# A change to a kernel

A Trainium2 kernel in raw Bass. Each change is traced through the code before it is run; then its result is given, and at the end why.

## The inputs

From the reference program:

~~~python
kernel_name = 'mk_flamingo_gated_d1_seqx_r4_7100e9'
~~~

The reference program's inputs, by name, type and shape:

~~~text
x: float32 [32, 112, 256]
ctx_1024: float32 [32, 375, 256]
g_xattn: float32 [1]
g_ffn: float32 [1]
L0_xattn_wq: float32 [256, 256]
L0_xattn_bq: float32 [256]
L0_xattn_wk: float32 [256, 256]
L0_xattn_bk: float32 [256]
L0_xattn_wv: float32 [256, 256]
L0_xattn_bv: float32 [256]
L0_xattn_wo: float32 [256, 256]
L0_xattn_bo: float32 [256]
L0_ffn_router_w: float32 [256, 8]
L0_ffn_w1: float32 [256, 1024]
L0_ffn_b1: float32 [1024]
L0_ffn_w2: float32 [1024, 256]
L0_ffn_b2: float32 [256]
~~~

## The kernel

This version passes the check below. Parts that the changes do not touch are left out, as marked.

~~~python
from contextlib import ExitStack
import concourse.bass as bass
from concourse import mybir
F32 = mybir.dt.float32
F32R = mybir.dt.float32r
ALU = mybir.AluOpType
ACT = mybir.ActivationFunctionType
AX = mybir.AxisListType
NB, SQ, D = 32, 112, 256
SK = 375
SKP = SK + 1
NH, DH = 16, 16
NPAIR = NH // 2
FF, NE = 1024, 8
GB = 2
NG = NB // GB
TOK = GB * SQ
DC = D // 128
FC = FF // 128
KC, KN = 3, SK // 3
SCALE = float(DH) ** -0.5
EPS = 1e-5
LAG = 4
LAST_PAIR = NB - GB
RING = 4
VW = DH + 1
HR = 3
W_PART = 512
def stages(text):
    out = []
    for word in text.split():
        word, _, late = word.replace("-", "+-").partition("+")
        name, _, i = word.partition(".")
        out.append((name, int(i or 0), int(late or 0)))
    return out
ORDER = [stages(text) for text in (
    """st.5+1 dh.0+2 s.11+1 n2+1 dn.0+2 st.6+1 wo+1 x2n+2 st.7+1 s.12+1 st.8+1 dh.1+2 st.9+1 dn.1+2 kd.0+1
       x2t s.13+1 st.10+1 s.14+1 kd.1+1 ql+1 k.0 k.1 s.15+1 st.11+1 lo.0 rt pv.0+1 pv.1+1 xn rx rw.0 rw.1
       pv.2+1 mt cl+1 pv.3+1 rw.2 rw.3 s.0 up.0 m s.1 up.1 s.2 up.2 lo.1 s.3 au+1 up.3 s.4 up.4 lo.2 s.5
       kd.0 up.5 s.6 lo.3 lo.4 up.6 s.7 xl n1 ct s.8 up.7 s.9 v.2+1 ct-1 st.0 s.10 st.1 kd.1 s.11 rw.4 v.0
       s.12 lo.5 xt s.13 v.1 cl st.2 s.14 st.3 v.2 lo.6 rw.5 st.4 s.15 ol+1 rw.6 q.0 st.5 s.0-1 st.6 q.1""",
    """mt st.7+1 s.1 st.8+1 s.2 k.0 st.9+1 st.10+1 s.3 k.1 st.11+1 pv.0+1 pv.1+1 pv.2+1 l1-1 pv.3+1 m s.4
       au+1 rw.7+1 s.5 st.0 v.0 n2+1 s.6 st.1 s.7 v.1 st.2 st.3 s.8 s.9 n1 wo+1 st.4 s.10 qs+1 lo.7+1 xb+2""")]
SPECIAL = {k: stages(text) for k, text in (
    (-3, """"""),
    (-2, """zp zq zr ld.3 zi wk ld.2 zh cx wq l1 xn tg ld.1 wv k.0 k.1 xt ct v.0 bo ka.0 ld.0 l1-2 q.0 ld.5 q.1
       xn-2 xt-2 ld.4 ld.6 v.1 w.0 v.2"""),
    (-1, """k.0 l1-3 ct v.0 wl xn-3 lw.0 k.1 q.0-1"""),
    (0, """s.0 s.1 cl+3 q.1 s.2 zy v.1+1 s.3 s.4 s.5 on+1 s.6 v.2+1 s.7 s.8 k.0 s.9 s.10 k.1 s.11 ld.7 qs+2 v.0
       s.12 ct xl s.13 v.1 w.1 s.14 s.15 kd.1+2 ql+1 v.2 cl+2 s.0-1"""),
    (1, """mt zo s.1 s.2 kd.0+2 v.0 zv s.3 s.4 v.1 kd.1+2 ct s.5 xt-1 s.6 st.0 xb+2 on+1 st.1 s.7 cl+2 wr k.0
       st.2 s.8 qs+1 lw.1 s.9 st.3 k.1 st.4 kd.0+1 s.10 q.0-1 cl+1 st.5 s.11 m q.1-1 s.12 st.6 w.2 lw.2 pv.0
       ct-1 s.13 st.7 s.14 st.8 s.15 v.2"""),
    (2, """mt pv.1+1 on+1 s.0 s.1 pv.2+1 s.2 s.3 st.9+1 st.10+1 s.4 s.5 kd.1+2 ql+1 st.11+1 s.6 cl+1 st.0 s.7
       st.1 s.8 st.2 s.9 pv.3+1 w.3 au+1 s.10 s.11 st.3 v.0 s.12 st.4 s.13 v.1 st.5 s.14 st.6 s.15 k.0 w.4
       s.0-1"""),
    (3, """mt kd.1+2 s.1 m+1 st.7+1 k.1+1 lw.3 st.8+1 v.2+1 st.9+1 kd.0+2 s.2 s.3 n1+1 xl+1 pv.0+1 st.10+1
       st.11+1 s.4 pv.1+1 w.5 st.0 st.1 s.5 s.6 pv.2+1 pv.3+1 n2+1 ct au+1 lw.4 st.2 s.7 s.8 k.0 st.3 st.4
       cl+1 on+1 n1 k.1 st.5 w.6 s.9 s.10 st.6 pv.0 qs+1 wo+1 s.11 n2 m lw.5 v.0 wo st.7 s.12 st.8 pv.1 s.13
       st.9 x2n+1 v.1 s.14 kd.0+1 s.15 st.10 kd.1+1 lw.6 v.2 st.11 x2t-1 s.0-1 pv.2 pv.3 w.7"""),
    (4, """mt lo.0 l1 s.1 up.0 s.2 up.1 rt lo.1 lo.2 ql+1 s.3 up.2 au+1 s.4 up.3 lo.3 up.4 s.5 s.6 k.0 lo.4 k.1
       s.7 s.8 lw.7 kd.0+1 n1 up.5 up.6 ct s.9 up.7 kd.1+1 s.10 v.0 st.0 xn s.11 st.1 n2 s.12 v.1 st.2 lo.5
       s.13 rx st.3 s.14 xt xb+3 st.4 xl pv.0 m s.15 st.5 st.6 s.0-1 q.0 q.1 lo.6"""),
    (5, """mt cl+2 st.7+1 s.1 st.8+1 k.0 s.2 rw.0+1 lo.7+1 st.9+1 st.10+1 rw.1+1 l1-1 rw.2+1 rw.3+1 k.1 s.3 ct
       st.11+1 kd.0+1 kd.1+1 cl+1 pv.1+1 pv.2+1 pv.3+1 s.4 au+1 v.2+1 s.5 st.0 st.1 s.6 v.0 m s.7 st.2 s.8
       st.3 rw.4+1 wo+1 st.4 qs+1 n1 rw.5+1 rw.6+1 s.9 xb+2 v.1 rw.7+1 s.10"""),
    (32, """st.5+1 s.11+1 n2+1 pv.0+1 st.6+1 s.12+1 st.7+1 s.13+1 wo+1 s.14+1 st.8+1 st.9+1 s.15+1 x2n+2 dh.0+2
       mt pv.1+1 pv.2+1 x2t st.10+1 st.11+1 dn.0+2 rt st.0 st.1 rx dh.1+2 st.2 rw.0 rw.1 rw.2 rw.3 st.3 au+1
       rw.4 pv.3+1 st.4 st.5 dn.1+2 st.6 rw.5 st.7 pv.0 rw.6 rw.7 lo.0 st.8 st.9 pv.1 st.10 st.11 n1 up.0
       lo.1 up.1 m pv.2 ol+1 lo.2 pv.3 n2"""),
    (33, """au+1 up.2+1 lo.3+1 up.3+1 lo.4+1 n1 up.4+1 lo.5+1 wo+1 n2 up.5+1 wo up.6+1 up.7+1 x2n+1 dh.0+1 ol
       dh.1+1"""),
    (34, """x2t dn.0+2 lo.6+2 rt dn.1+2 lo.7+2 rx rw.0 up.0 up.1 lo.0 rw.1 lo.1 lo.2 up.2 up.3 lo.3 rw.2 rw.3
       rw.4 up.4 up.5 lo.4 lo.5 up.6 lo.6 ol-1 rw.5 rw.6 up.7 lo.7 dh.0 rw.7 dh.1 dn.0 dn.1"""),
    (35, """"""),
)}
FIRST, LAST = -3, NB + LAG - 1
BATCH = {"k": 2, "v": 2, "q": GB, "wo": -2, "up": -LAG, "dh": -LAG, "dn": -LAG}
def order_of(k):
    return SPECIAL.get(k, ORDER[k % GB])
def bank_plan():
    plan, last, kept = {}, 1, {}
    for k in range(FIRST, LAST + 1):
        for stage in order_of(k):
            op, i, late = stage
            if op not in BATCH or not 0 <= k - late + BATCH[op] < NB:
                continue
            if op == "dn":
                plan[k, stage] = kept.pop(i)
            else:
                last = 1 - (next(iter(kept.values())) if len(kept) == 1 else last)
                plan[k, stage] = last
                if op == "dh":
                    kept[i] = last
    return plan
BANKS = bank_plan()
class At:
    def __init__(self, it, k):
        self.it, self.k = it, k
        self.j = k % GB
        self.ring = k % RING
        self.par = k % 2
        self.gpar = (k // GB) % 2
        self.gquad = (k // GB) % 4
        self.order = order_of(k)
        self.exists = not isinstance(it, int) or 0 <= k < NB
    def shift(self, d):
        return At(self.it, self.k + d)
    def count(self, per, off=0):
        return self.it * (8 * per) + self.k * per + off
    def group(self, per=1, off=0):
        return self.it * (8 // GB * per) + (self.k // GB) * per + off
def past(value):
    return not isinstance(value, int) or value > 0
def held(engine, passed, *waits):
    for s, v in waits:
        if past(v):
            engine.wait_ge(s, v)
            engine.sem_inc(passed, 1)
def build(nc, x, ctxT, g_xattn, g_ffn, wq, bq, wk, bk, wv, bv, wo, bo, wr, w1, b1, w2, b2, out):
    with ExitStack() as ctx:
        def sb(name, shape, dt=F32):
            return ctx.enter_context(nc.sbuf_tensor(name, shape, dt))
        def ps(name):
            return ctx.enter_context(nc.psum_tensor(name, [128, 512], F32))
        def sem(name):
            return ctx.enter_context(nc.semaphore(name))
        WQ = [sb("WQ_HI", [128, DC, D], F32R), sb("WQ_LO", [128, DC, D], F32R)]
        WK = [sb("WK_HI", [128, DC, D], F32R), sb("WK_LO", [128, DC, D], F32R)]
        WV = [sb("WV_HI", [128, DC, D], F32R), sb("WV_LO", [128, DC, D], F32R)]
        WO = sb("WO", [128, DC, D])
        WR = sb("WR", [128, DC, NE])
# ... lines 133 to 135 left out
        BQ = sb("BQ", [128, DC])
        BK = sb("BK", [128, DC])
        B1 = sb("B1", [128, FC])
        BV = sb("BV", [KN, D])
        BO = sb("BO", [SQ, D])
        B2 = sb("B2", [SQ, D])
        GATE = sb("GATE", [128, 2])
        TG = sb("TG", [128, 2])
        IDENT = sb("IDENT", [128, 128])
        MHALF = sb("MHALF", [SQ, GB])
        X = sb("X", [SQ, 4, GB, D])
        CTRAW = sb("CTRAW", [128, DC, SK])
        CT = [sb("CT_HI", [128, 2, DC, SKP], F32R), sb("CT_LO", [128, 2, DC, SKP], F32R)]
# ... lines 149 to 152 left out
        XN = sb("XN", [SQ, GB, D])
        XT = [sb("XT_HI", [128, DC, TOK], F32R), sb("XT_LO", [128, DC, TOK], F32R)]
        QHI = sb("QHI", [128, DC, TOK], F32R)
        QLO = sb("QLO", [128, DC, TOK], F32R)
        QS = sb("QS", [128, 2, 2, NPAIR, TOK], F32R)
        KHI = sb("KHI", [128, DC, SKP], F32R)
        KLO = sb("KLO", [128, DC, SKP], F32R)
        KS = sb("KS", [128, RING, NPAIR, SKP], F32R)
        VA = sb("VA", [KN, RING, KC, NH, VW])
        NEGM = sb("NEGM", [SQ, 2, NH])
        MHI = sb("MHI", [NH, SQ], F32R)
        MLO = sb("MLO", [NH, SQ], F32R)
        PROBS = sb("PROBS", [128, KC * NH * SQ])
        AU = sb("AU", [128, 4 * SQ])
        RINV = sb("RINV", [SQ, 4, 4])
        AN = sb("AN", [SQ, 4, 4, DH])
        ANT = sb("ANT", [128, DC, SQ])
        X1 = sb("X1", [SQ, 2, GB, D])
        BST2 = sb("BST2", [SQ, GB, 6])
        MV2 = sb("MV2", [SQ, 2, GB, 2])
        VE2 = sb("VE2", [SQ, GB])
        RSTD2 = sb("RSTD2", [SQ, GB])
        HG = sb("HG", [128, HR, TOK])
        HT = [sb("HT_HI", [128, FC, TOK], F32R), sb("HT_LO", [128, FC, TOK], F32R)]
        LG = sb("LG", [SQ, GB, NE])
        SORTED = sb("SORTED", [SQ, GB, NE])
        DIFF = sb("DIFF", [SQ, GB, NE])
        ER = sb("ER", [SQ, GB, NE])
        ZR = sb("ZR", [SQ, 4, GB])
        PR = sb("PR", [SQ, GB, 2])
        WN = sb("WN", [SQ, GB, 2])
        WS = sb("WS", [SQ, GB])
        WT = sb("WT", [SQ, GB])
        QD = nc.dram_tensor("q_parts", (2, 2, 64, DC * TOK), F32, kind="Internal").ap()
        S_BANK = [ps("S0"), ps("S1")]
        T_BANK = [ps("T0"), ps("T1")]
        P_BANK = [ps("P0"), ps("P1")]
        OT = ps("OT")
        TR = ps("TR")
        sp_passed = sem("sp_passed")
        dve_passed = sem("dve_passed")
        pool_passed = sem("pool_passed")
# ... lines 195 to 206 left out
        x_loaded = [sem("x_loaded0"), sem("x_loaded1")]
        ct_loaded = sem("ct_loaded")
        ct_hi_done = sem("ct_hi_done")
        ct_lo_done = sem("ct_lo_done")
        pads_zeroed = sem("pads_zeroed")
        qs_low_zeroed = sem("qs_low_zeroed")
# ... lines 213 to 286 left out
        dn_ready = sem("dn_ready")
        y_done = sem("y_done")
        out_stored = sem("out_stored")
        QS_LOADS = 3 * 2
        N_PROJ = 1 + 2
        N_REST = 1 + 2 + 1 + 4
        TURNED = TR[:, 0:DC * TOK].rearrange("p (c n) -> p c n", c=DC)
        B2W = XN[:, 0, :]
        PT = PROBS[:, :].rearrange("p (k n) -> p k n", k=KC)
        def raw(first, chunks, width):
            return PROBS[:, first:first + chunks * width].rearrange("p (c n) -> p c n", c=chunks)
        THIRD = NH * SQ
        WK_IN, WV_IN, WQ_IN = raw(0, DC, D), raw(THIRD, DC, D), raw(2 * THIRD, DC, D)
        W_IN = HG[:, :, :].rearrange("p r n -> p (r n)")[:, 0:W_PART]
        def w_part(i):
            if i < 4:
                c, n = i % 2, slice(W_PART * (i // 2), W_PART * (i // 2 + 1))
                return w1[c * 128:(c + 1) * 128, n], W_IN, W1[0][:, c, n], W1[1][:, c, n]
            c = slice(2 * (i - 4), 2 * (i - 3))
            return (w2[c.start * 128:c.stop * 128].rearrange("(c p) n -> p c n", p=128),
                    W_IN.rearrange("p (c n) -> p c n", c=2), W2[0][:, c, :], W2[1][:, c, :])
        def head(h):
            return 2 * NPAIR // DC * (h // 2 % DC) + 2 * (h // 2 // DC) + h % 2
        def move_k(engine, b, high):
            for p in (0, 2, 1, 3):
                slots = KS[32 if high else 0:96 if high else 32, b.ring, DC * p:DC * (p + 1), :]
                part = (KHI if high else KLO)[32 * p:32 * p + 32, :, :].rearrange("p c n -> p (c n)").bitcast(F32)
                if high:
                    part = part.unsqueeze(1).to_broadcast([32, 2, DC * SKP])
                engine.dma_start(slots.rearrange("p c n -> p (c n)").bitcast(F32),
                                 part).then_inc(khi_moved if high else klo_moved, 16)
        SPLIT = {"wk": (WK_IN, WK, wk_loaded, wk_split), "wq": (WQ_IN, WQ, wq_loaded, wq_split),
                 "wv": (WV_IN, WV, wv_loaded, wv_split)}
        LOW_ON_DVE = ("wk", "wq")
        block = ctx.enter_context(nc.Block())
        def run(engine, step):
            for k in range(FIRST, LAST + 1):
                step(At(0, k))
        @block.sync
        def _(sp):
            def load(dst, src, loaded):
                sp.dma_start(dst, src).then_inc(loaded, 16)
            def at(first, n):
                return slice(first, first + n) if isinstance(first, int) else bass.ds(sp.snap(first), n)
            def stack_q(g):
                for hh in range(2):
                    for first, step, part in ((DH * hh, 1, 0), (32 + 2 * DH * hh, 2, 0), (33 + 2 * DH * hh, 2, 1)):
                        sp.dma_start(QS[first:first + step * DH:step, g.gpar, hh, :, :].rearrange(
                                         "r (p c) n -> r p (c n)", c=DC).bitcast(F32),
                                     QD[part, hh].rearrange("(p r) n -> r p n", p=4)).then_inc(qs_loaded, 16)
            def step(now):
                for op, i, late in now.order:
                    b = now.shift(-late)
                    nxt, nn, n4 = b.shift(1), b.shift(2), b.shift(4)
                    prv, ng, pg = b.shift(-1), b.shift(GB), b.shift(-LAG)
                    if op == "ld":
                        if i == 0:
                            load(X[:, 0, :, :], x[0:GB].rearrange("j q d -> q j d"), x_loaded[0])
                        if i == 1:
                            load(WQ_IN, wq.rearrange("(c p) n -> p c n", p=128), wq_loaded)
                        if i == 2:
                            load(CTRAW[:, :, :], ctxT[0].rearrange("p (c n) -> p c n", c=DC), ct_loaded)
                        if i == 3:
                            load(WK_IN, wk.rearrange("(c p) n -> p c n", p=128), wk_loaded)
                        if i == 4:
                            load(BQ[:, :], bq, bias_loaded)
                            load(BK[:, :], bk, bias_loaded)
                        if i == 5:
                            load(WV_IN, wv.rearrange("(c p) n -> p c n", p=128), wv_loaded)
                        if i == 6:
                            load(BV[:, :], bv.partition_broadcast(KN), proj_loaded)
                            for col, src in enumerate((g_xattn, g_ffn)):
                                load(GATE[:, col:col + 1], src.partition_broadcast(128), proj_loaded)
                        if i == 7:
                            load(X[:, 1, :, :], x[GB:2 * GB].rearrange("j q d -> q j d"), x_loaded[1])
                    if op == "lw":
                        src, raw_in, _, _ = w_part(i)
                        if i:
                            sp.wait_ge(w_split, 2 * i)
                        load(raw_in, src, w_loaded)
                    if op == "wl":
                        load(B1[:, :], b1, rest_loaded)
# ... lines 369 to 371 left out
                        for i in range(2):
                            for c in range(DC):
                                load(WO[64 * i + 32 * c:64 * i + 32 * c + 32, :, :],
                                     wo[128 * c + 32 * i:128 * c + 32 * i + 96].rearrange("(k r) n -> r k n", r=32)[:, 0:3:2, :],
                                     rest_loaded)
                    if op == "m" and prv.exists:
                        cols = slice(prv.j * SQ, (prv.j + 1) * SQ)
                        held(sp, sp_passed, (mhi_done, prv.count(1, 1)))
                        sp.dma_start(QS[96:97, prv.gpar, :, :, cols].bitcast(F32), MHI[:, :].bitcast(F32)).then_inc(m_loaded, 16)
                        held(sp, sp_passed, (mlo_done, prv.count(1, 1)))
                        sp.dma_start(QS[97:98, prv.gpar, :, :, cols].bitcast(F32), MLO[:, :].bitcast(F32)).then_inc(m_loaded, 16)
                    if op == "ql" and nxt.exists:
                        held(sp, sp_passed, (qhi_stored, nxt.group(32, 32)), (qlo_stored, nxt.group(32, 32)),
                             (st_ready, b.group(12 * GB)))
                        if b.k == -1:
                            sp.wait_ge(qs_low_zeroed, 1)
                            sp.wait_ge(qs_high_zeroed, 1)
                        if nxt.k == GB:
                            sp.wait_ge(qs_next_zeroed, 1)
                        stack_q(nxt)
                    if op == "kd" and nn.exists:
                        held(sp, sp_passed, (st_ready, nn.count(12, -36)),
                             (khi_done if i == 0 else klo_done, nn.count(2, 2)))
                        move_k(sp, nn, i == 0)
                    if op == "cl" and n4.exists:
                        src = ctxT[n4.k:n4.k + 1].rearrange("o p (c n) -> (o p) c n", c=DC)
                        held(sp, sp_passed, (ct_lo_done, n4.count(1)))
                        sp.dma_start(CTRAW[:, :, :], src).then_inc(ct_loaded, 16)
                    if op == "qs" and ng.exists:
                        held(sp, sp_passed, (qs_loaded, ng.group(QS_LOADS * 16)), (qhi_done, ng.group(DC, DC)))
                        for hh in range(2):
                            sp.dma_start(QD[0, hh], QHI[64 * hh:64 * hh + 64, :, :].rearrange(
                                "p c n -> p (c n)").bitcast(F32)).then_inc(qhi_stored, 16)
                        held(sp, sp_passed, (qlo_done, ng.group(DC, DC)))
                        for hh in range(2):
                            sp.dma_start(QD[1, hh], QLO[64 * hh:64 * hh + 64, :, :].rearrange(
                                "p c n -> p (c n)").bitcast(F32)).then_inc(qlo_stored, 16)
                    if op == "xl" and b.exists and b.shift(2 * GB).exists:
                        src = x[at(b.group(GB, 2 * GB), GB)].rearrange("j q d -> q j d")
                        held(sp, sp_passed, (x1_done, b.group(GB, -GB)), (xn_done, b.group(GB, GB)))
                        sp.dma_start(X[:, b.shift(2 * GB).gquad, :, :], src).then_inc(x_loaded[b.gpar], 16)
                    if op == "ol" and pg.exists:
                        dst = out[at(pg.group(GB), GB)].rearrange("j q d -> q j d")
                        held(sp, sp_passed, (y_done, pg.group(GB, GB)))
                        sp.dma_start(dst, X1[:, pg.gpar, :, :]).then_inc(out_stored, 16)
            run(sp, step)
            sp.wait_ge(out_stored, 16 * NG)
        @block.gpsimd
        def _(pool):
            latest = [(ident_done, 2)]
            def rstd(mv, ve, res, ve_sem, res_sem, n):
                pool.tensor_scalar(ve[:, :], mv[:, :, 1], EPS, None, ALU.add).then_inc(ve_sem, 1)
                pool.wait_ge(ve_sem, n)
                pool.tensor_tensor(res[:, :], ve[:, :], MHALF[:, :], ALU.pow).then_inc(res_sem, 1)
                latest[0] = (res_sem, n)
            def step(now):
                for op, i, late in now.order:
                    b = now.shift(-late)
                    ng, lg, pg = b.shift(GB), b.shift(-GB), b.shift(-LAG)
                    if op == "zh":
                        pool.memset(MHALF[:, :], -0.5).then_inc(mhalf_done, 1)
                    if op == "zi":
                        pool.memset(IDENT[:, :], 0.0).then_inc(ident_done, 1)
                        pool.wait_ge(ident_done, 1)
                        pool.affine_select(out=IDENT[:, :], in_=IDENT[:, :], compare_op=ALU.not_equal, fill=1.0,
                                           base=0, pattern=[[-1, 128]], channel_multiplier=1).then_inc(ident_done, 1)
                    if op == "zr":
                        pool.memset(QS[:, 0, 0, :, :].bitcast(F32), 0.0).then_inc(qs_low_zeroed, 1)
                        latest[0] = (qs_low_zeroed, 1)
# ... lines 441 to 457 left out
                    if op == "bo":
# ... lines 459 to 462 left out
                        latest[0] = (bo_done, 1)
                    if op == "ct" and b.shift(3).exists:
                        n3 = b.shift(3)
                        last = n3.shift(-2)
                        held(pool, pool_passed, (k_ready, last.count(2, 2)), (v_ready, last.count(3, 3)), (ct_loaded, n3.count(16, 16)))
                        pool.tensor_copy(CT[0][:, n3.par, :, 0:SK], CTRAW[:, :, :]).then_inc(ct_hi_done, 1)
                        pool.wait_ge(ct_hi_done, n3.count(1, 1))
                        pool.tensor_tensor(CT[1][:, n3.par, :, 0:SK], CTRAW[:, :, :],
                                           CT[0][:, n3.par, :, 0:SK].bitcast(F32), ALU.subtract).then_inc(ct_lo_done, 1)
                        latest[0] = (ct_lo_done, n3.count(1, 1))
                    if op == "on":
                        slot = b.k + 1
                        pool.wait_ge(*latest[0])
                        pool.memset(KS[96:98, slot, :, :].bitcast(F32), 1.0).then_inc(ones_done, 1)
                        pool.wait_ge(ones_done, slot + 1)
                    if op == "lo" and pg.exists and not (pg.k == LAST_PAIR and i % 2):
                        n = pg.group(FC, i // 2 + 1 if pg.k == LAST_PAIR else i + 1)
                        if i == 0 and past(pg.group(GB)):
                            pool.wait_ge(dn_ready, pg.group(GB))
                        pool.wait_ge(gelu_done, pg.group(FC, i + 1))
# ... lines 483 to 487 left out
                    if op == "l1" and ng.exists:
                        held(pool, pool_passed, (mv1_done, ng.group(GB, GB)))
                        if ng.k == 0:
                            pool.wait_ge(mhalf_done, 1)
                        rstd(MV1[:, :], VE1, RSTD1, ve1_done, rstd1_done, ng.group(1, 1))
                    if op == "x2n" and lg.exists:
                        held(pool, pool_passed, (mv2_done, lg.group(GB, GB)))
                        rstd(MV2[:, lg.gpar], VE2, RSTD2, ve2_done, rstd2_done, lg.group(1, 1))
                    if op == "rw" and i == 7 and pg.exists and pg.k != LAST_PAIR:
                        for t in range(GB):
                            held(pool, pool_passed, (wt_done, pg.group(1, 1)), (x1b_done, pg.group(GB, t)))
                            pool.tensor_scalar(B2W, B2[:, :], WT[:, t:t + 1], None, ALU.mult).then_inc(b2w_done, 1)
                            pool.wait_ge(b2w_done, pg.group(GB, t + 1))
                            pool.tensor_tensor(X1[:, pg.gpar, t, :], X1[:, pg.gpar, t, :], B2W,
                                               ALU.add).then_inc(x1b_done, 1)
                        latest[0] = (x1b_done, pg.group(GB, GB))
                    if op == "xb" and b.shift(1).exists:
                        nxt = b.shift(1)
                        held(pool, pool_passed, (xn_done, nxt.group(GB, GB)))
                        pool.tensor_tensor(X[:, nxt.gquad, :, :], X[:, nxt.gquad, :, :],
                                           BO[:, :].unsqueeze(1).to_broadcast([SQ, GB, D]), ALU.add).then_inc(xb_done, 1)
                        latest[0] = (xb_done, nxt.group(1, 1))
            run(pool, step)
        @block.scalar
        def _(act):
            def step(now):
                for stage in now.order:
                    op, i, late = stage
                    b = now.shift(-late)
                    nn, prv, pp2 = b.shift(2), b.shift(-1), b.shift(-2)
                    ng, pg = b.shift(GB), b.shift(-LAG)
                    bank = P_BANK[BANKS.get((now.k, stage), 0)]
                    if op in SPLIT:
                        raw_in, parts, loaded, split = SPLIT[op]
                        act.wait_ge(loaded, 16)
                        act.activation(parts[0][:, :, :], raw_in, ACT.Copy).then_inc(split, 1)
                    if op == "w":
                        _, raw_in, high, _ = w_part(i)
                        act.wait_ge(w_loaded, 16 * (i + 1))
                        act.activation(high, raw_in, ACT.Copy).then_inc(w_split, 1)
                    if op == "ka" and nn.exists:
                        if past(nn.count(12, -36)):
                            act.wait_ge(st_ready, nn.count(12, -36))
                        act.wait_ge(khi_done if i == 0 else klo_done, nn.count(2, 2))
                        move_k(act, nn, i == 0)
                    if op == "cx":
                        act.wait_ge(ct_loaded, 16)
                        act.activation(CT[0][:, 0, :, 0:SK], CTRAW[:, :, :], ACT.Copy).then_inc(ct_hi_done, 1)
                    if op == "tg":
                        act.wait_ge(proj_loaded, 16 * N_PROJ)
                        act.activation(TG[:, :], GATE[:, :], ACT.Tanh).then_inc(tanh_done, 1)
                    if op == "mt" and prv.exists:
                        act.wait_ge(mt_ready, prv.count(1, 1))
                        if past(prv.count(32)):
                            act.wait_ge(m_loaded, prv.count(32))
                        act.activation(MHI[:, :], TR[0:NH, 0:SQ], ACT.Copy).then_inc(mhi_done, 1)
                    if op == "k" and nn.exists:
                        if nn.k == 0:
                            act.wait_ge(bias_loaded, 32)
                        act.wait_ge(k_ready, nn.count(2, i + 1))
                        if past(nn.count(64)):
                            act.wait_ge(khi_moved, nn.count(64))
                        act.activation(KHI[:, i, :], bank[:, 0:SKP], ACT.Identity,
                                       bias=BK[:, i:i + 1]).then_inc(khi_done, 1)
                    if op == "xt" and ng.exists:
                        act.wait_ge(xt_ready, ng.group(1, 1))
                        if pg.exists:
                            act.wait_ge(lg_ready, pg.group(1, 1))
                        act.activation(XT[0][:, :, :], TURNED, ACT.Copy).then_inc(xthi_done, 1)
                    if op == "q" and ng.exists:
                        if ng.k == 0:
                            act.wait_ge(bias_loaded, 32)
                        act.wait_ge(q_ready, ng.group(DC, i + 1))
                        if past(ng.group(32)):
                            act.wait_ge(qhi_stored, ng.group(32))
                        act.activation(QHI[:, i, :], bank[:, 0:TOK], ACT.Identity,
                                       bias=BQ[:, i:i + 1]).then_inc(qhi_done, 1)
                    if op == "st" and prv.exists:
                        pp, k = i // KC, i % KC
                        if prv.k == 0 and i == 0:
                            for split in (wk_split, wq_split, wv_split):
                                act.wait_ge(split, 2)
                        act.wait_ge(st_ready, prv.count(12, i + 1))
                        if past(prv.count(4, pp - 3)):
                            act.wait_ge(pv_done, prv.count(4, pp - 3))
                        act.activation(PT[0:KN, k, pp * 4 * SQ:(pp + 1) * 4 * SQ], T_BANK[i % 2][0:KN, 0:4 * SQ],
                                       ACT.Exp, scale=SCALE).then_inc(exp_done, 1)
                    if op == "au" and prv.exists:
                        act.wait_ge(pv_done, prv.count(4, 4))
                        if past(prv.count(1)):
                            act.wait_ge(ot_turned, prv.count(1))
                        act.activation(AU[:, :], OT[:, 0:4 * SQ], ACT.Copy).then_inc(au_done, 1)
                    if op == "n2" and pp2.exists:
                        act.wait_ge(an_turned, pp2.count(1, 1))
                        if past(pp2.count(1)):
                            act.wait_ge(wo_ready, pp2.count(1))
                        act.activation(ANT[:, :, :], TR[:, 0:DC * SQ].rearrange("p (c q) -> p c q", c=DC),
                                       ACT.Copy).then_inc(ant_done, 1)
                    if op == "x2t" and pg.exists:
                        act.wait_ge(x2t_ready, pg.group(1, 1))
                        act.activation(XT[0][:, :, :], TURNED, ACT.Copy).then_inc(x2thi_done, 1)
                    if op == "up" and pg.exists:
                        act.wait_ge(up_ready, pg.group(FC, i + 1))
                        if pg.k == LAST_PAIR and i >= HR:
                            free = (i - HR) // 2 + 1
                            act.wait_ge(*((odd_split, free) if (i - HR) % 2 else (htlo_done, pg.group(FC, free))))
                        elif past(pg.group(FC, i + 1 - HR)):
                            act.wait_ge(htlo_done, pg.group(FC, i + 1 - HR))
                        if pg.k == 0 and i == 0:
                            act.wait_ge(w_split, 16)
                            act.wait_ge(rest_loaded, 16 * N_REST)
                        act.activation(HG[:, i % HR, :], bank[:, 0:TOK], ACT.Gelu_apprx_tanh,
                                       bias=B1[:, i:i + 1]).then_inc(gelu_done, 1)
                    if op == "rx" and pg.exists:
                        act.wait_ge(diff_done, pg.group(1, 1))
                        act.activation(ER[:, :, :], DIFF[:, :, :], ACT.Exp).then_inc(er_done, 1)
            run(act, step)
        @block.vector
        def _(dve):
            def step(now):
                for stage in now.order:
                    op, i, late = stage
                    b = now.shift(-late)
                    nn, prv, pp2 = b.shift(2), b.shift(-1), b.shift(-2)
                    ng, lg, pg = b.shift(GB), b.shift(-GB), b.shift(-LAG)
                    bank = P_BANK[BANKS.get((now.k, stage), 0)]
                    if op == "zp":
# ... lines 615 to 625 left out
                    if op == "cx":
                        dve.wait_ge(ct_hi_done, 1)
                        dve.tensor_tensor(CT[1][:, 0, :, 0:SK], CTRAW[:, :, :],
                                          CT[0][:, 0, :, 0:SK].bitcast(F32), ALU.subtract).then_inc(ct_lo_done, 1)
                    if op == "tg":
                        dve.wait_ge(tanh_done, 1)
# ... lines 632 to 637 left out
                    if op == "mt" and prv.exists:
                        dve.wait_ge(mhi_done, prv.count(1, 1))
                        if past(prv.count(32)):
                            dve.wait_ge(m_loaded, prv.count(32))
                        dve.tensor_tensor(MLO[:, :], TR[0:NH, 0:SQ], MHI[:, :].bitcast(F32),
                                          ALU.subtract).then_inc(mlo_done, 1)
                    if op == "s" and b.exists:
                        dve.wait_ge(s_ready, b.count(16, i + 1))
                        if i == 0 and past(b.count(1, -1)):
                            dve.wait_ge(mt_ready, b.count(1, -1))
                        col = NPAIR * (i % 2) + i // 2
                        dve.tensor_reduce(NEGM[:, b.par, col:col + 1], S_BANK[i % 2][0:SQ, 0:SK], AX.X, ALU.max,
                                          negate=True).then_inc(max_done, 1)
                    if op == "k" and nn.exists:
                        if nn.k == 0:
                            dve.wait_ge(bias_loaded, 32)
                        dve.wait_ge(khi_done, nn.count(2, i + 1))
                        if past(nn.count(64)):
                            dve.wait_ge(klo_moved, nn.count(64))
                        dve.scalar_tensor_tensor(out=KLO[:, i, :], in0=bank[:, 0:SKP], scalar=BK[:, i:i + 1],
                                                 in1=KHI[:, i, :].bitcast(F32), op0=ALU.add,
                                                 op1=ALU.subtract).then_inc(klo_done, 1)
                    if op == "q" and ng.exists:
                        if ng.k == 0:
                            dve.wait_ge(bias_loaded, 32)
                        dve.wait_ge(qhi_done, ng.group(DC, i + 1))
                        if past(ng.group(32)):
                            dve.wait_ge(qlo_stored, ng.group(32))
                        dve.scalar_tensor_tensor(out=QLO[:, i, :], in0=bank[:, 0:TOK],
                                                 scalar=BQ[:, i:i + 1], in1=QHI[:, i, :].bitcast(F32),
                                                 op0=ALU.add, op1=ALU.subtract).then_inc(qlo_done, 1)
                    if op == "v" and nn.exists:
                        dve.wait_ge(v_ready, nn.count(3, i + 1))
                        if i == 0 and past(nn.count(4, -12)):
                            dve.wait_ge(pv_done, nn.count(4, -12))
                        dve.tensor_tensor(VA[:, nn.ring, i, :, 0:DH],
                                          bank[0:KN, 0:D].rearrange("p (h d) -> p h d", h=NH),
                                          BV[:, :].rearrange("p (h d) -> p h d", h=NH), ALU.add).then_inc(v_done, 1)
                    if op == "n1" and pp2.exists:
                        turned = TR[0:SQ, 0:512].rearrange("p (s j e) -> p s j e", s=4, j=4)
                        dve.wait_ge(ot_turned, pp2.count(1, 1))
                        dve.reciprocal(RINV[:, :, :], turned[:, :, :, DH]).then_inc(rinv_done, 1)
                        dve.wait_ge(rinv_done, pp2.count(1, 1))
                        if past(pp2.count(1)):
                            dve.wait_ge(an_turned, pp2.count(1))
                        dve.tensor_tensor(AN[:, :, :, :], turned[:, :, :, 0:DH],
                                          RINV[:, :, :].unsqueeze(3).to_broadcast([SQ, 4, 4, DH]),
                                          ALU.mult).then_inc(an_done, 1)
                    if op == "wo" and pp2.exists:
                        dve.wait_ge(wo_ready, pp2.count(1, 1))
                        dve.wait_ge(xb_done, pp2.group(1, 1))
                        if pp2.j == 0 and past(pp2.group(16, -16)):
                            dve.wait_ge(out_stored, pp2.group(16, -16))
                        x1 = X1[:, pp2.gpar, pp2.j, :]
                        dve.scalar_tensor_tensor(out=x1, in0=bank[0:SQ, 0:D], scalar=TG[0:SQ, 0:1],
                                                 in1=X[:, pp2.gquad, pp2.j, :], op0=ALU.mult,
                                                 op1=ALU.add).then_inc(x1_done, 1)
                        dve.wait_ge(x1_done, pp2.count(1, 1))
                        dve.bn_stats(BST2[:, pp2.j, :], x1).then_inc(stats2_done, 1)
                        held(dve, dve_passed, (stats2_done, pp2.count(1, 1)))
                        if pp2.j == 0:
                            held(dve, dve_passed, (x2n_done, pp2.group(GB, -GB)))
                        dve.bn_aggr(MV2[:, pp2.gpar, pp2.j, :], BST2[:, pp2.j, :]).then_inc(mv2_done, 1)
                    if op == "l1" and ng.exists:
                        dve.wait_ge(x_loaded[ng.gpar], ng.it * (8 // GB // 2 * 16) + ng.k // GB // 2 * 16 + 16)
                        for t in range(GB):
                            dve.bn_stats(BST1[:, t, :], X[:, ng.gquad, t, :]).then_inc(stats1_done, 1)
                        for t in range(GB):
                            held(dve, dve_passed, (stats1_done, ng.group(GB, t + 1)))
                            dve.bn_aggr(MV1[:, t, :], BST1[:, t, :]).then_inc(mv1_done, 1)
                    if op == "xn" and ng.exists:
                        dve.wait_ge(rstd1_done, ng.group(1, 1))
                        for t in range(GB):
                            dve.tensor_scalar(XN[:, t, :], X[:, ng.gquad, t, :], MV1[:, t, 0:1], RSTD1[:, t:t + 1],
                                              ALU.subtract, ALU.mult).then_inc(xn_done, 1)
                    if op in ("xt", "x2t"):
                        g, ready, done = (ng, xthi_done, xtlo_done) if op == "xt" else (pg, x2thi_done, x2tlo_done)
                        if g.exists:
                            dve.wait_ge(ready, g.group(1, 1))
                            dve.tensor_tensor(XT[1][:, :, :], TURNED, XT[0][:, :, :].bitcast(F32),
                                              ALU.subtract).then_inc(done, 1)
                    if op == "x2n" and lg.exists:
                        dve.wait_ge(rstd2_done, lg.group(1, 1))
                        for t in range(GB):
                            dve.tensor_scalar(XN[:, t, :], X1[:, lg.gpar, t, :], MV2[:, lg.gpar, t, 0:1],
                                              RSTD2[:, t:t + 1], ALU.subtract, ALU.mult).then_inc(x2n_done, 1)
                    if op == "rt" and pg.exists:
                        dve.wait_ge(lg_ready, pg.group(1, 1))
                        dve.tensor_reduce(LG[:, :, :],
                                          TR[0:SQ, 0:GB * 2 * NE].rearrange("p (t h e) -> p t e h", t=GB, h=2),
                                          AX.X, ALU.add).then_inc(lg_done, 1)
                        held(dve, dve_passed, (lg_done, pg.group(1, 1)))
                        for t in range(GB):
                            dve.max(SORTED[:, t, :], LG[:, t, :]).then_inc(sort_done, 1)
                        dve.wait_ge(sort_done, pg.group(GB, GB))
                        dve.tensor_tensor(DIFF[:, :, :], SORTED[:, :, :], SORTED[:, :, 0:1].to_broadcast([SQ, GB, NE]),
                                          ALU.subtract).then_inc(diff_done, 1)
                    if op == "rw" and pg.exists:
                        n = pg.group(1, 1)
                        if i == 0:
# ... lines 738 to 761 left out
                        if i == 7:
                            dve.wait_ge(ws_done, n)
                            if past(pg.group(GB)):
                                dve.wait_ge(x1b_done, pg.group(GB))
                            dve.tensor_scalar(WT[:, :], WS[:, :], TG[0:SQ, 1:2], None, ALU.mult).then_inc(wt_done, 1)
                            if pg.k == LAST_PAIR:
                                dve.wait_ge(wt_done, n)
                                for t in range(GB):
                                    rows = X1[:, pg.gpar, t, :]
                                    dve.scalar_tensor_tensor(out=rows, in0=B2[:, :], scalar=WT[:, t:t + 1], in1=rows,
                                                             op0=ALU.mult, op1=ALU.add).then_inc(x1b_done, 1)
                    if op == "lo" and pg.k == LAST_PAIR and i % 2:
                        n = i // 2 + 1
                        if i == 1:
# ... lines 776 to 779 left out
                        dve.tensor_tensor(HT[1][:, i, :], HG[:, i % HR, :], HT[0][:, i, :].bitcast(F32),
                                          ALU.subtract).then_inc(odd_split, 1)
                    if op == "dn" and pg.exists:
                        dve.wait_ge(dn_ready, pg.group(GB, i + 1))
                        dve.wait_ge(wt_done, pg.group(1, 1))
                        dve.wait_ge(x1b_done, pg.group(GB, i + 1))
                        y = X1[:, pg.gpar, i, :]
                        dve.scalar_tensor_tensor(out=y, in0=bank[0:SQ, 0:D], scalar=WT[:, i:i + 1],
                                                 in1=y, op0=ALU.mult, op1=ALU.add).then_inc(y_done, 1)
            run(dve, step)
        @block.tensor
        def _(pe):
            last = {0: [], 1: [], "TR": []}
            def take(bank, read_sem, value):
                for s, n in last[bank]:
                    pe.wait_ge(s, n)
                last[bank] = [(read_sem, value)]
            def exact(out, lhs, rhs, chunks=range(DC), first=0, last=DC - 1):
                for c in chunks:
                    for n, (a, w) in enumerate(((0, 0), (0, 1), (1, 0))):
                        mm = pe.matmul(out, lhs(a, c), rhs(w, c), start=(c == first and n == 0),
                                       stop=(c == last and n == 2))
                return mm
            def step(now):
                for stage in now.order:
                    op, i, late = stage
                    b = now.shift(-late)
                    nn, prv, pp2 = b.shift(2), b.shift(-1), b.shift(-2)
                    ng, pg = b.shift(GB), b.shift(-LAG)
                    p = BANKS.get((now.k, stage), 0)
                    if op == "mt" and prv.exists:
# ... lines 811 to 813 left out
                    if op == "s" and b.exists:
                        if i == 0:
# ... lines 816 to 822 left out
                            pe.wait_ge(qs_loaded, b.group(QS_LOADS * 16, QS_LOADS * 16))
                        if past(b.count(16, i - 1)):
                            pe.wait_ge(max_done, b.count(16, i - 1))
                        pe.matmul(S_BANK[i % 2][0:SQ, 0:SKP], QS[0:96, b.gpar, i % 2, i // 2, b.j * SQ:(b.j + 1) * SQ],
# ... lines 827 to 882 left out
                    if op == "k" and nn.exists:
# ... lines 884 to 887 left out
                        if i == 0:
                            pe.wait_ge(ct_lo_done, nn.count(1, 1))
                        exact(P_BANK[p][:, 0:SKP], lambda part, c: WK[part][:, c, i * 128:(i + 1) * 128],
                              lambda part, c: CT[part][:, nn.par, c, :]).then_inc(k_ready, 1)
                    if op == "v" and nn.exists:
# ... lines 893 to 895 left out
                        if i == 0:
                            pe.wait_ge(ct_lo_done, nn.count(1, 1))
                        exact(P_BANK[p][0:KN, 0:D], lambda part, c: CT[part][:, nn.par, c, i * KN:(i + 1) * KN],
                              lambda part, c: WV[part][:, c, :]).then_inc(v_ready, 1)
# ... lines 900 to 962 left out
def kernel(**inputs):
# ... lines 964 to 966 left out
    def columns(v):
        return np.ascontiguousarray(np.reshape(v, (-1, 128)).T)
    def heads_apart(w):
        return np.ascontiguousarray(w.reshape(-1, DC, 4, 2, DH).transpose(0, 1, 3, 2, 4).reshape(w.shape))
# ... lines 971 to 992 left out
    aps = {n: nc.dram_tensor(f"in_{n}", v.shape, mybir.dt.from_np(v.dtype), kind="ExternalInput").ap()
           for n, v in laid.items()}
    out = nc.dram_tensor("out_y", (NB, SQ, D), F32, kind="ExternalOutput").ap()
# ... lines 996 to 999 left out
~~~

## The check

Each version is built for the chip and then run in the instruction-level simulator with its race detector on. The run must end, and the outputs must be finite and agree with the reference within bounds. A version can fail by a data race, a semaphore race, a deadlock, NaN or inf, wrong values, a read of memory that it has not written, or a refusal by the build. The simulator fills memory that was never written with NaN and refuses most reads of bytes that still belong to an earlier tile.

## Change 1, to the kernel above

~~~diff
--- before.py
+++ after.py
@@ -337,7 +337,7 @@
             def step(now):
                 for op, i, late in now.order:
                     b = now.shift(-late)
-                    nxt, nn, n4 = b.shift(1), b.shift(2), b.shift(4)
+                    nxt, nn = b.shift(1), b.shift(2)
                     prv, ng, pg = b.shift(-1), b.shift(GB), b.shift(-LAG)
                     if op == "ld":
                         if i == 0:
@@ -393,10 +393,6 @@
                         held(sp, sp_passed, (st_ready, nn.count(12, -36)),
                              (khi_done if i == 0 else klo_done, nn.count(2, 2)))
                         move_k(sp, nn, i == 0)
-                    if op == "cl" and n4.exists:
-                        src = ctxT[n4.k:n4.k + 1].rearrange("o p (c n) -> (o p) c n", c=DC)
-                        held(sp, sp_passed, (ct_lo_done, n4.count(1)))
-                        sp.dma_start(CTRAW[:, :, :], src).then_inc(ct_loaded, 16)
                     if op == "qs" and ng.exists:
                         held(sp, sp_passed, (qs_loaded, ng.group(QS_LOADS * 16)), (qhi_done, ng.group(DC, DC)))
                         for hh in range(2):
@@ -410,10 +406,6 @@
                         src = x[at(b.group(GB, 2 * GB), GB)].rearrange("j q d -> q j d")
                         held(sp, sp_passed, (x1_done, b.group(GB, -GB)), (xn_done, b.group(GB, GB)))
                         sp.dma_start(X[:, b.shift(2 * GB).gquad, :, :], src).then_inc(x_loaded[b.gpar], 16)
-                    if op == "ol" and pg.exists:
-                        dst = out[at(pg.group(GB), GB)].rearrange("j q d -> q j d")
-                        held(sp, sp_passed, (y_done, pg.group(GB, GB)))
-                        sp.dma_start(dst, X1[:, pg.gpar, :, :]).then_inc(out_stored, 16)
             run(sp, step)
             sp.wait_ge(out_stored, 16 * NG)
         @block.gpsimd
@@ -515,7 +507,7 @@
                     op, i, late = stage
                     b = now.shift(-late)
                     nn, prv, pp2 = b.shift(2), b.shift(-1), b.shift(-2)
-                    ng, pg = b.shift(GB), b.shift(-LAG)
+                    ng, n4, pg = b.shift(GB), b.shift(4), b.shift(-LAG)
                     bank = P_BANK[BANKS.get((now.k, stage), 0)]
                     if op in SPLIT:
                         raw_in, parts, loaded, split = SPLIT[op]
@@ -541,6 +533,15 @@
                         if past(prv.count(32)):
                             act.wait_ge(m_loaded, prv.count(32))
                         act.activation(MHI[:, :], TR[0:NH, 0:SQ], ACT.Copy).then_inc(mhi_done, 1)
+                    if op == "cl" and n4.exists:
+                        if past(n4.count(1)):
+                            act.wait_ge(ct_lo_done, n4.count(1))
+                        act.dma_start(CTRAW[:, :, :], ctxT[n4.k:n4.k + 1].rearrange(
+                            "o p (c n) -> (o p) c n", c=DC)).then_inc(ct_loaded, 16)
+                    if op == "ol" and pg.exists:
+                        act.wait_ge(y_done, pg.group(GB, GB))
+                        act.dma_start(out[pg.group(GB):pg.group(GB) + GB].rearrange("j q d -> q j d"),
+                                      X1[:, pg.gpar, :, :]).then_inc(out_stored, 16)
                     if op == "k" and nn.exists:
                         if nn.k == 0:
                             act.wait_ge(bias_loaded, 32)
~~~

### Trace

1. The diff, hunk by hunk.
- Sync step header: `n4` leaves the tuple.
- Sync `cl` block removed: the DMA into `CTRAW`, its held wait on `ct_lo_done`, and 16 on `ct_loaded`.
- Sync `ol` block removed: the held wait on `y_done`, the DMA from `X1` to `out`, and 16 on `out_stored`. The final `sp.wait_ge(out_stored, 16 * NG)` stays.
- Scalar step header: `n4 = b.shift(4)` added.
- Scalar `cl` and `ol` blocks added after `mt` with the same buffers, semaphores and values, using plain waits in place of `held`.

2. Names and legality. In the sync step, `n4` was used only by the removed `cl` block among the printed lines. Lines 369 to 371 are left out inside the `wl` branch and cannot be judged. On the scalar side `n4` is defined before use. The Trainium skill's DMA page says that plain DMAs may be issued from ACT as well as SP, both through hardware descriptor generation. `ctxT` and `CTRAW` are DRAM and SBUF, and no PSUM operand appears. With `it` = 0, every `count` and `group` is a plain integer, so `out[pg.group(GB):...]` is a static slice and `at` did nothing more. This closes legality.

3. Does the new DMA into `CTRAW` race with its readers? For n4 = 1 the wait is `ct_lo_done` >= 1. That increment belongs to the vector `cx` subtract, which itself waited for `ct_hi_done`, so the scalar copy has finished as well. In the middle, n4 = 10 waits for 10, the end of the pool subtract for context 9. That subtract waited for its own high copy. For n4 = 31 the wait is 31. Both readers are covered every time, so `act.wait_ge(ct_lo_done, n4.count(1))` closes it.

4. Where in its queue does the scalar engine reach the first `cl`? Orders -3, -2 and -1 contain no `cl`. Order 0 starts `s.0 s.1 cl+3`, so b = -3 and n4 = 1. This is the load of context 1 and raises `ct_loaded` from 16 to 32. The only other printed increment of `ct_loaded` is `ld` 2, for context 0. So `ct_loaded` is 16 until the scalar queue has passed all its stages of orders -2 and -1.

On the old sync queue the same point was nearly free. The stages there were `ld.3 ld.2 ld.1 ld.0 ld.5 ld.4 ld.6`, then `wl` and `lw.0`; `lw` waits only `if i`. After them `cl+3` needed only `ct_lo_done` >= 1, so sync could run ahead.

5. Who needs context 1 before that point? Order -2 holds `ct` with b = -2 and n3 = 1, so last = -1. The pool waits are `k_ready` >= 0 and `v_ready` >= 0, both skipped by `past`, and then `ct_loaded` >= `n3.count(16,16)` = 32. The pool therefore stops at `ct` of order -2 until `cl+3` has been issued and has landed. `ct_lo_done` stays at 1, from `cx`.

6. Does any scalar stage in front of `cl+3` need the pool to get past that `ct`? Order -1 begins `k.0`, with b = -1 and nn = 1. The scalar lines are `act.wait_ge(k_ready, nn.count(2, i + 1))`, which is `k_ready` >= 3. Order -2 has `k.0 k.1` with nn = 0, giving `k_ready` = 2.

The third increment comes from the tensor engine's `k` stage for nn = 1, i = 0. It runs `pe.wait_ge(ct_lo_done, nn.count(1, 1))`, which is `ct_lo_done` >= 2, before `exact(...)`. Lines 884 to 887 are left out, but the printed wait stands before the matmuls in any case.

`ct_lo_done` = 2 is raised only by the pool `ct` of n3 = 1, because `cx` is the only other writer and occurs once. The chain is:
- scalar `k.0` of order -1 waits for the tensor `k.0`;
- tensor `k.0` waits for pool `ct` of order -2;
- pool `ct` waits for the load of context 1;
- that load is issued by scalar `cl+3` of order 0, behind scalar `k.0` of order -1.

The cycle is closed.

7. Can some order break it? Each queue issues its own waits in program order, and `run` walks k upward and `now.order` from left to right. The waits are conditions on counts, so timing cannot satisfy them. A DMA waits on its issuing sequencer before dispatch, and the Trainium skill's DMA page says that the DMA engines themselves never wait on semaphores. Nothing else can start the load.

8. A second cycle lies even earlier. Order -2 ends `l1-2 q.0 ld.5 q.1 xn-2 xt-2`. The pool's `l1-2` (ng = 2) follows the blocked `ct`, so `rstd1_done` stays at 1. The vector engine's `xn-2` waits for `rstd1_done` >= 2. The scalar `xt-2` waits for `xt_ready` >= 2. The tensor lines for `xt` are left out, so whether they wait for that `xn` is not printed. The cycle of step 6 needs none of them.

9. Steady state, briefly. In `ORDER[0]` the pool's `ct-1` at an even k waits for `ct_loaded` >= 16(k+5), raised by `cl` with n4 = k+4. The scalar stages between them are `st.0 st.1 xt`. The printed waits of `st` name `st_ready` and `pv_done`, and `xt` names `xt_ready` and `lg_ready`; none is raised by a pool stage after `ct-1`. No fault shows there, though tensor lines behind those counts are left out. It would not be reached.

10. The moved `ol`. For group 0 it appears at k = 5 or later. It waits for `y_done` >= 2, raised by the two `dn` stages on vector, and then stores `X1`. For a later group, `wo` waits for `out_stored` before it overwrites the same half. In `ORDER[1]`, `ol+1` is the tail of the even text: k = 6 gives b = 5, pg = 1, group 0, and `dn.0+2 dn.1+2` stand earlier in that text. The store follows its producers in the order. The data order is held by `y_done`, and the run stops before this matters.

11. Weighing. The data order of both moved transfers is sound. The queue they joined is not free to reach `cl+3`: scalar `k.0` of order -1 needs context 1 split, while its load now sits behind it. This is met in the prologue on every schedule, before any output is stored. The forecast is a hang, with pool at `ct_loaded` >= 32, tensor at `ct_lo_done` >= 2 if it gets that far, and scalar at `k_ready` >= 3 or already at `xt_ready` >= 2.

Verdict before the run: it deadlocks (chance of passing: 2 in 100).

### Result

The version deadlocked.

~~~text
DeadlockException: Deadlock detected!
simulate(): machine quiescent with 20 timeline(s) still parked — deadlock:
  core 0 I-102: parked on SemWait { wait: SyncWait { sync_type: semaphore, id: 145, ant_name: Some("khi_done"), wait_mode: sem_ge_imm, wait_value: Some(4), wait_reg: None }, receive_overhead_ns: 0 }
  core 0 I-1202: parked on SemWait { wait: SyncWait { sync_type: semaphore, id: 117, ant_name: Some("ct_loaded"), wait_mode: sem_ge_imm, wait_value: Some(32), wait_reg: None }, receive_overhead_ns: 8 }
  core 0 I-2464: parked on SemWait { wait: SyncWait { sync_type: semaphore, id: 137, ant_name: Some("xt_ready"), wait_mode: sem_ge_imm, wait_value: Some(2), wait_reg: None }, receive_overhead_ns: 8 }
  core 0 I-4817: parked on SemWait { wait: SyncWait { sync_type: semaphore, id: 134, ant_name: Some("rstd1_done"), wait_mode: sem_ge_imm, wait_value: Some(2), wait_reg: None }, receive_overhead_ns: 7 }
[cut]
~~~

## Trying a fix

Steps 5 and 8 found it: pool parks on `ct_loaded` 32, vector on `rstd1_done` 2, scalar on `xt_ready` 2. The cut message omits PE. Loads must precede their `ct` in the scalar queue; the last two `ol` must follow their `dn`, since they show the same slip.

~~~diff
--- before.py
+++ after.py
@@ -44,24 +44,24 @@
 SPECIAL = {k: stages(text) for k, text in (
     (-3, """"""),
-    (-2, """zp zq zr ld.3 zi wk ld.2 zh cx wq l1 xn tg ld.1 wv k.0 k.1 xt ct v.0 bo ka.0 ld.0 l1-2 q.0 ld.5 q.1
+    (-2, """zp zq zr ld.3 zi wk ld.2 zh cx wq l1 xn tg ld.1 wv cl+1 k.0 k.1 xt ct v.0 bo ka.0 ld.0 l1-2 q.0 ld.5 q.1
        xn-2 xt-2 ld.4 ld.6 v.1 w.0 v.2"""),
-    (-1, """k.0 l1-3 ct v.0 wl xn-3 lw.0 k.1 q.0-1"""),
-    (0, """s.0 s.1 cl+3 q.1 s.2 zy v.1+1 s.3 s.4 s.5 on+1 s.6 v.2+1 s.7 s.8 k.0 s.9 s.10 k.1 s.11 ld.7 qs+2 v.0
-       s.12 ct xl s.13 v.1 w.1 s.14 s.15 kd.1+2 ql+1 v.2 cl+2 s.0-1"""),
-    (1, """mt zo s.1 s.2 kd.0+2 v.0 zv s.3 s.4 v.1 kd.1+2 ct s.5 xt-1 s.6 st.0 xb+2 on+1 st.1 s.7 cl+2 wr k.0
-       st.2 s.8 qs+1 lw.1 s.9 st.3 k.1 st.4 kd.0+1 s.10 q.0-1 cl+1 st.5 s.11 m q.1-1 s.12 st.6 w.2 lw.2 pv.0
+    (-1, """k.0 cl+1 l1-3 ct v.0 wl xn-3 lw.0 k.1 q.0-1"""),
+    (0, """s.0 s.1 q.1 s.2 zy v.1+1 s.3 s.4 s.5 on+1 s.6 v.2+1 s.7 s.8 k.0 cl+1 s.9 s.10 k.1 s.11 ld.7 qs+2 v.0
+       s.12 ct xl s.13 v.1 w.1 s.14 s.15 kd.1+2 ql+1 v.2 s.0-1"""),
+    (1, """mt zo s.1 s.2 kd.0+2 v.0 zv s.3 s.4 v.1 kd.1+2 cl+1 ct s.5 xt-1 s.6 st.0 xb+2 on+1 st.1 s.7 wr k.0
+       st.2 s.8 qs+1 lw.1 s.9 st.3 k.1 st.4 kd.0+1 s.10 q.0-1 cl st.5 s.11 m q.1-1 s.12 st.6 w.2 lw.2 pv.0
        ct-1 s.13 st.7 s.14 st.8 s.15 v.2"""),
-    (2, """mt pv.1+1 on+1 s.0 s.1 pv.2+1 s.2 s.3 st.9+1 st.10+1 s.4 s.5 kd.1+2 ql+1 st.11+1 s.6 cl+1 st.0 s.7
+    (2, """mt pv.1+1 on+1 s.0 s.1 pv.2+1 s.2 s.3 st.9+1 st.10+1 s.4 s.5 kd.1+2 ql+1 st.11+1 s.6 cl st.0 s.7
        st.1 s.8 st.2 s.9 pv.3+1 w.3 au+1 s.10 s.11 st.3 v.0 s.12 st.4 s.13 v.1 st.5 s.14 st.6 s.15 k.0 w.4
        s.0-1"""),
     (3, """mt kd.1+2 s.1 m+1 st.7+1 k.1+1 lw.3 st.8+1 v.2+1 st.9+1 kd.0+2 s.2 s.3 n1+1 xl+1 pv.0+1 st.10+1
        st.11+1 s.4 pv.1+1 w.5 st.0 st.1 s.5 s.6 pv.2+1 pv.3+1 n2+1 ct au+1 lw.4 st.2 s.7 s.8 k.0 st.3 st.4
-       cl+1 on+1 n1 k.1 st.5 w.6 s.9 s.10 st.6 pv.0 qs+1 wo+1 s.11 n2 m lw.5 v.0 wo st.7 s.12 st.8 pv.1 s.13
+       cl on+1 n1 k.1 st.5 w.6 s.9 s.10 st.6 pv.0 qs+1 wo+1 s.11 n2 m lw.5 v.0 wo st.7 s.12 st.8 pv.1 s.13
        st.9 x2n+1 v.1 s.14 kd.0+1 s.15 st.10 kd.1+1 lw.6 v.2 st.11 x2t-1 s.0-1 pv.2 pv.3 w.7"""),
     (4, """mt lo.0 l1 s.1 up.0 s.2 up.1 rt lo.1 lo.2 ql+1 s.3 up.2 au+1 s.4 up.3 lo.3 up.4 s.5 s.6 k.0 lo.4 k.1
        s.7 s.8 lw.7 kd.0+1 n1 up.5 up.6 ct s.9 up.7 kd.1+1 s.10 v.0 st.0 xn s.11 st.1 n2 s.12 v.1 st.2 lo.5
        s.13 rx st.3 s.14 xt xb+3 st.4 xl pv.0 m s.15 st.5 st.6 s.0-1 q.0 q.1 lo.6"""),
-    (5, """mt cl+2 st.7+1 s.1 st.8+1 k.0 s.2 rw.0+1 lo.7+1 st.9+1 st.10+1 rw.1+1 l1-1 rw.2+1 rw.3+1 k.1 s.3 ct
-       st.11+1 kd.0+1 kd.1+1 cl+1 pv.1+1 pv.2+1 pv.3+1 s.4 au+1 v.2+1 s.5 st.0 st.1 s.6 v.0 m s.7 st.2 s.8
+    (5, """mt cl+1 st.7+1 s.1 st.8+1 k.0 s.2 rw.0+1 lo.7+1 st.9+1 st.10+1 rw.1+1 l1-1 rw.2+1 rw.3+1 k.1 s.3 ct
+       st.11+1 kd.0+1 kd.1+1 pv.1+1 pv.2+1 pv.3+1 s.4 au+1 v.2+1 s.5 st.0 st.1 s.6 v.0 m s.7 st.2 s.8
        st.3 rw.4+1 wo+1 st.4 qs+1 n1 rw.5+1 rw.6+1 s.9 xb+2 v.1 rw.7+1 s.10"""),
     (32, """st.5+1 s.11+1 n2+1 pv.0+1 st.6+1 s.12+1 st.7+1 s.13+1 wo+1 s.14+1 st.8+1 st.9+1 s.15+1 x2n+2 dh.0+2
@@ -69,9 +69,9 @@
        rw.4 pv.3+1 st.4 st.5 dn.1+2 st.6 rw.5 st.7 pv.0 rw.6 rw.7 lo.0 st.8 st.9 pv.1 st.10 st.11 n1 up.0
        lo.1 up.1 m pv.2 ol+1 lo.2 pv.3 n2"""),
-    (33, """au+1 up.2+1 lo.3+1 up.3+1 lo.4+1 n1 up.4+1 lo.5+1 wo+1 n2 up.5+1 wo up.6+1 up.7+1 x2n+1 dh.0+1 ol
+    (33, """au+1 up.2+1 lo.3+1 up.3+1 lo.4+1 n1 up.4+1 lo.5+1 wo+1 n2 up.5+1 wo up.6+1 up.7+1 x2n+1 dh.0+1
        dh.1+1"""),
     (34, """x2t dn.0+2 lo.6+2 rt dn.1+2 lo.7+2 rx rw.0 up.0 up.1 lo.0 rw.1 lo.1 lo.2 up.2 up.3 lo.3 rw.2 rw.3
-       rw.4 up.4 up.5 lo.4 lo.5 up.6 lo.6 ol-1 rw.5 rw.6 up.7 lo.7 dh.0 rw.7 dh.1 dn.0 dn.1"""),
-    (35, """"""),
+       rw.4 up.4 up.5 lo.4 lo.5 up.6 lo.6 rw.5 rw.6 up.7 lo.7 dh.0 rw.7 dh.1 dn.0 dn.1"""),
+    (35, """ol+2 ol"""),
 )}
 FIRST, LAST = -3, NB + LAG - 1
~~~

Contexts 1 to 8 now load on scalar after the previous `ct` and before their own; 9 to 31 keep their places. Groups 14 and 15 are stored after scalar's last compute, so `x2t` and `up.7` cannot sit behind their `y_done` waits. Each context loads once and each group is stored once. Left-out tensor waits might still close a cycle where pool pauses at `ct-1`, but the printed order supports a pass. Chance of passing: 85 in 100.

The patched version passed the check.

The run confirms both transfers on the scalar queue in the simulator; the patched version was not run on a chip. The patch cures the fault, though no hunk was tested alone. "Loads must precede their `ct`" is too strong: the even contexts from 10 to 30 load behind their `ct-1`. For context 1 "the previous `ct`" is `cx`. Group 14's store now stands behind all of order 34; by the printed lines, `ol+1` behind `dn.1+2` in that order would also follow its producers, but the tensor lines are left out.

## Why change 1 failed

The rule comes from the code: each engine takes its waits in program order, so a DMA placed behind a wait cannot start what that wait needs. In the passing kernel `cl` and `ol` sat on sync, which could wait without holding back scalar compute. The same rule governs the last stores: a store may not wait on scalar for a `y_done` whose producers need a later scalar stage.

A chip would hang too: the same waits sit on its sequencers, and the Trainium skill's DMA page says that a DMA's wait happens on the issuing sequencer.

The trace in hindsight. Steps 4 to 6 decided it. Step 5 named the parked `ct_loaded`, and step 8 the parked `xt_ready` and `rstd1_done`, resting one link on left-out lines; the result settles that scalar stopped there, before `k.0`.

Step 8 is false in "Order -2 ends": `ld.4 ld.6 v.1 w.0 v.2` follow.

Step 10 is false in "In `ORDER[1]`, `ol+1` is the tail of the even text": the even text is `ORDER[0]`, and `rw.6 q.0 st.5 s.0-1 st.6 q.1` follow `ol+1` there. Its "The store follows its producers in the order" holds for k = 6 but not in orders 33 and 34. In order 33 `ol` waits for `y_done` >= 30, while its `dn.0+2 dn.1+2` stand in order 34 behind vector `x2t`, which needs scalar `x2t` behind `ol`. In order 34 `ol-1` needs 32, ahead of `dn.0 dn.1` and of scalar `up.7`. This second deadlock was missed (not run). The patched version lacks it: its `ol+2 ol` stand in order 35, behind those `dn` stages.

To carry over. When a DMA with its wait moves to another engine's queue, list every wait that now stands ahead of it there, in the prologue and the last orders as well as a middle trip, and check that none needs that DMA or a stage placed after it. Check likewise that the DMA's own wait needs no stage behind it in that queue.
